# A change to a kernel

A Trainium2 kernel in raw Bass. Each change is traced through the code before it is run; then its result is given, and at the end why.

## The inputs

The reference program's inputs, by name, type and shape:

~~~text
x: float32 [6250, 64]
src: int32 [200000]
dst: int32 [200000]
edge_type_16: int32 [200000]
edge_type_32: int32 [200000]
L0_gnn_weight: float32 [16, 64, 64]
L1_gnn_basis: float32 [30, 64, 64]
L1_gnn_coeff: float32 [32, 30]
L1_gnn_self_weight: float32 [64, 64]
L1_gnn_bias: float32 [64]
~~~

## The kernel

This version passes the check below. Parts that the changes do not touch are left out, as marked.

~~~python
import concourse.bass as bass
from concourse import mybir
from contextlib import ExitStack
def two_layer_gnn_kernel(nc, x, src, dst, type16, type32, weight0, basis, coeff, self_weight, bias, out):
    f32, i32, bf16 = mybir.dt.float32, mybir.dt.int32, mybir.dt.bfloat16
    ALU, ACT, AX = mybir.AluOpType, mybir.ActivationFunctionType, mybir.AxisListType
    N, D = x.shape
    E = src.shape[0]
    R = (weight0.shape[0], coeff.shape[0])
    NB = basis.shape[0]
    P = 128
    D1 = D + 1
    TT = 50
    NP = N // TT
    assert NP * TT == N and NP <= P
    CH = 10
    NCH = TT // CH
    CP = CH // 2
    GT = 16
    GE = GT * P
    G = -(-E // GE)
    assert G % 2 == 0
    LASTE = E - (G - 1) * GE
    LASTT = -(-LASTE // P)
    REST = -LASTE % P
    NW = P // GT
    KEYS = [NW * R[l] for l in range(2)]
    COLS = 128
    HALVES = [KEYS[l] // COLS for l in range(2)]
    RC = COLS // NW
    M = [D1, D]
    MP = [D1, 2 * D]
    assert HALVES == [1, 2]
    BANKT = 4
    UNITS = GT // BANKT
    PICKS = [2, 2]
    SPAN = P
    MAXW = (N - 1) // NW + 1
    MAXV = (N - 1) // SPAN + 1
    VBITS = MAXV.bit_length()
    ROW = 80
    NO_EDGE = -1000000
    EPS = 1e-5
    table = [nc.dram_tensor(f"table{l}", (P * TT, D), f32, kind="Internal").ap() for l in range(2)]
    table_v = [table[l].rearrange("(p t) f -> p (t f)", p=P) for l in range(2)]
    x_v = x.rearrange("(p t) f -> p (t f)", t=TT)
    out_v = out.rearrange("(p t) f -> p (t f)", t=TT)
    ctx = ExitStack()
    with ctx:
        def sb(name, shape, dt=f32):
            return ctx.enter_context(nc.sbuf_tensor(name, shape, dt))
        def sem(name):
            return ctx.enter_context(nc.semaphore(name))
        def sems(name):
            return [sem(f"{name}{l}") for l in range(2)]
        xs = sb("xs", [P, TT, D])
        h = sb("h", [P, TT, D])
        h3 = sb("h3", [P, TT, 3, D], bf16)
        scratch = sb("scratch", [P, max(D * D, TT * D)])
        bas = scratch[0:NB, 0:D * D]
        hT = scratch[:, 0:TT * D].rearrange("p (j n) -> p j n", n=P)
        rest = scratch[:, 0:TT * D].rearrange("p (t f) -> p t f", f=D)
        sends = scratch[:, :].bitcast(bf16)[:, 0:TT * P].rearrange("p (t e) -> p t e", e=P)
        srcB = sb("srcB", [P, P], i32)
        offset = sb("offset", [P, P], bf16)
        first = sb("first", [P, 1])
        iotaT = sb("iotaT", [P, TT, 8], bf16)
        accT = sb("accT", [D1, P * TT])
        W = [sb("W0", [D1, R[0], D1]), sb("W1", [P, RC, D])]
        selfW = sb("selfW", [P, P])
        biasB = sb("biasB", [P, 1, D])
        srcT = sb("srcT", [P, G, GT])
        keyT = [sb(f"keyT{l}", [P, G + 1, GT]) for l in range(2)]
        gath = sb("gath", [P, 2, GT, ROW])
        idx = sb("idx", [P, 2, GT], i32)
        onehot = sb("onehot", [P, 2, 2048])
        agg = sb("agg", [P, RC, GT, NW])
        natx = sb("natx", [P, 2048])
        keyw = sb("keyw", [P, GT])
        iotaK = [sb(f"iotaK{l}", [P, HALVES[l], RC, NW]) for l in range(2)]
        iotaS = sb("iotaS", [P, SPAN])
# ... lines 82 to 86 left out
        ident = sb("ident", [P, P])
        rep = sb("rep", [GT, P])
        rowf = sb("rowf", [1, 3, P])
        rows = sb("rows", [1, 3, P], i32)
        BASE, WINS, SPANS = range(3)
        COUNTS = 1
        tmin = sb("tmin", [P, GT])
        tmax = sb("tmax", [P, GT])
        trel = sb("trel", [P, GT])
        tminT = sb("tminT", [GT, P])
        gm = sb("gm", [P, 8])
        GMIN, GMAX, GW, GV = range(4)
        gi = sb("gi", [P, 2], i32)
        gj = sb("gj", [P, 2], i32)
        lane = sb("lane", [P, 1], i32)
        lane8i = sb("lane8i", [P, 1], i32)
        lane8 = sb("lane8", [P, 1])
        coT = sb("coT", [NB, R[1]])
# ... lines 105 to 110 left out
        sq = sb("sq", [P, CH, D])
        rdeg = sb("rdeg", [P, TT])
        nat = [onehot[0:G, 0, :], agg[0:G, :, :, :].rearrange("p r c n -> p (r c n)"), onehot[0:G, 1, :],
               natx[0:G, :]]
        nat_i = [t.bitcast(i32) for t in nat]
        SRC, DST, T16, T32 = range(4)
        hot_v = [onehot[:, :, :].rearrange("p a n -> p (a n)")[:, 0:GT * KEYS[l]]
                 .rearrange("p (c k) -> p c k", c=GT) for l in range(2)]
        ps = ctx.enter_context(nc.psum_tensor("ps", [P, 8, 512], f32))
        ps_flat = ps[:, :, :].rearrange("p b n -> p (b n)")
        ps_y = [ps[:, 4, 0:M[l]] for l in range(2)]
        ps_acc = [ps[0:M[l], 5, 0:SPAN] for l in range(2)]
        ps_out = [ps[:, 2 * i:2 * i + 2, 0:480].rearrange("p b (t n) -> p b t n", n=96) for i in range(2)]
        ps_hT = [ps_flat[:, (4 + 2 * i) * 512:(4 + 2 * i) * 512 + CP * P] for i in range(2)]
        ps_self = ps_flat[:, 0:TT * D]
        ps_pick = ps[:, 6, 0:3 * D]
        ps_rel = ps[0:GT, 6, 0:G]
        ps_slot = ps[:, 6, P:P + G]
        ps_rows = ps[0:1, 7, 0:3 * P]
        accT_t = accT[:, :].rearrange("d (p t) -> d t p", t=TT)
        s_pad = sem("s_pad")
        s_xzero = [sem("s_xzero_first"), sem("s_xzero_rest")]
        s_x = [sem("s_x_first"), sem("s_x_rest")]
        s_src = sem("s_src")
        s_edges = sem("s_edges")
        s_wzero = sem("s_wzero")
        s_w = sem("s_w")
        s_basis = sem("s_basis")
# ... lines 139 to 158 left out
        s_w1ps = sem("s_w1ps")
        s_w1 = sem("s_w1")
        s_eps = sem("s_eps")
        s_table = sem("s_table")
        s_ln, s_centered, s_sq = sems("s_ln"), sems("s_centered"), sems("s_sq")
        s_var, s_std, s_h = sems("s_var"), sems("s_std"), sems("s_h")
        s_store = sems("s_store")
        s_hTps, s_hT, s_selfps, s_self = [sem(n) for n in ("s_hTps", "s_hT", "s_selfps", "s_self")]
        s_idx = sems("s_idx")
        s_gath = [[[sem(f"s_gath{l}{b}{u}") for u in range(UNITS)] for b in range(2)] for l in range(2)]
        s_group = sems("s_group")
        s_hi, s_rest, s_mid, s_lo = sems("s_hi"), sems("s_rest"), sems("s_mid"), sems("s_lo")
        s_srcB, s_offset, s_sends = sems("s_srcB"), sems("s_offset"), sems("s_sends")
        s_pickps, s_picked = sems("s_pickps"), sems("s_picked")
        s_keyw = sems("s_keyw")
        s_hot = sems("s_hot")
        s_tiles = sems("s_tiles")
        s_agg = sems("s_agg")
        s_yps = sems("s_yps")
        s_y = sems("s_y")
        s_slotw = sems("s_slotw")
        s_slotv = sems("s_slotv")
        s_slothot = sems("s_slothot")
        s_spanstep = sems("s_spanstep")
        s_span = sems("s_span")
        s_acc = sems("s_acc")
        s_keypad = sem("s_keypad")
        s_rowf = sem("s_rowf")
        s_zeroed, s_outps, s_outev = sems("s_zeroed"), sems("s_outps"), sems("s_outev")
        s_xsum = sem("s_xsum")
        s_base = sem("s_base")
# ... lines 190 to 192 left out
            def __init__(self, eng, s):
                self.eng, self.s, self.n = eng, s, 0
            def step(self, ins):
                self.n += 1
                ins.then_inc(self.s, 1)
                self.eng.wait_ge(self.s, self.n)
        def chunk(t, c):
            return t[:, c * CH:(c + 1) * CH, :]
        class Count:
            def __init__(self, eng, name, high):
                self.eng, self.reg, self.high = eng, eng.alloc_register(name), high
            def zero(self):
                self.eng.reg_mov(self.reg, 0)
            def add(self, n):
                self.eng.reg_add(self.reg, self.reg, n)
            def value(self):
                return self.eng.snap(self.reg, min_val=0, max_val=self.high)
        def group_counts(eng, g):
            both = eng.value_load(rows[0:1, COUNTS, bass.ds(g, 1)], min_val=0, max_val=MAXW << VBITS | MAXV)
            wins = eng.snap(both >> VBITS, min_val=1, max_val=MAXW)
            spans = eng.snap(both & ((1 << VBITS) - 1), min_val=1, max_val=MAXV)
            return wins, spans
        def gathers(l, g, b, u):
            if b == 0 and u == UNITS - 1:
                return (g >> 1) * (16 * (BANKT - PICKS[l])) + 16 * BANKT
            if isinstance(g, int) and g == G - 1:
                return 16 * (BANKT * (G // 2 - 1) + min(max(LASTT - u * BANKT, 0), BANKT))
            return ((g - b) >> 1) * (16 * BANKT) + 16 * BANKT
        block = ctx.enter_context(nc.Block())
        @block.sync
        def _(sp):
            for i, (t0, t1) in enumerate(((0, CH), (CH, TT))):
                for p0, p1 in ((0, 96), (96, 112), (112, NP)):
                    if p0 == 96:
                        sp.wait_ge(s_xzero[i], 1)
                    sp.dma_start(xs[p0:p1, t0:t1, :].rearrange("p t f -> p (t f)"), x_v[p0:p1, t0 * D:t1 * D])\
                      .then_inc(s_x[i], 16)
            sp.wait_ge(s_pad, 4)
            for a, arr, s in ((DST, dst, s_edges), (T16, type16, s_edges), (T32, type32, s_edges)):
                t = nat_i[a]
                sp.dma_start(t[0:96, :], arr[0:96 * GE].rearrange("(g e) -> g e", e=GE)).then_inc(s, 16)
                sp.dma_start(t[96:G - 1, :], arr[96 * GE:(G - 1) * GE].rearrange("(g e) -> g e", e=GE))\
                  .then_inc(s, 16)
                sp.dma_start(t[G - 1:G, 0:LASTE], arr[(G - 1) * GE:E].rearrange("(g e) -> g e", g=1))\
                  .then_inc(s, 16)
            for e0, e1 in ((LASTE, LASTE + REST), (LASTE + REST, GE)):
                if e1 > e0:
                    sp.dma_start(nat_i[DST][G - 1:G, e0:e1], dst[E - (e1 - e0):E].rearrange("(g e) -> g e", g=1))\
                      .then_inc(s_edges, 16)
            for l in range(2):
                for c in range(NCH):
                    sp.wait_ge(s_h[l], c + 1)
                    sp.dma_start(table_v[l][:, c * (CH * D):(c + 1) * (CH * D)],
                                 chunk(h, c).rearrange("p t f -> p (t f)")).then_inc(s_store[l], 16)
                with sp.Fori(0, G // 2 - 1) as i:
                    for b in range(PICKS[l]):
                        sp.wait_ge(s_offset[l], i * PICKS[l] + (b + 1))
                        sp.dma_start(srcB[:, :], src[bass.ds(i * (2 * GE) + (2 * GE + (GT - PICKS[l] + b) * P), P)]
                                     .rearrange("(a e) -> a e", a=1).broadcast_to([P, P])).then_inc(s_srcB[l], 16)
            for c in range(NCH):
                sp.wait_ge(s_final, c + 1)
                for p0, p1 in ((0, 112), (112, NP)):
                    sp.dma_start(out_v[p0:p1, c * (CH * D):(c + 1) * (CH * D)],
                                 h[p0:p1, c * CH:(c + 1) * CH, :].rearrange("p t f -> p (t f)"))\
                      .then_inc(s_out, 16)
            sp.wait_ge(s_out, 32 * NCH)
        @block.gpsimd
        def _(pool):
            nc.gpsimd.memset(xs[96:P, CH:TT, :], 0.0).then_inc(s_xzero[1], 1)
            pool.wait_ge(s_xzero[1], 1)
            nc.gpsimd.memset(W[0][:, :, :], 0.0).then_inc(s_wzero, 1)
            nc.gpsimd.memset(selfW[:, :], 0.0).then_inc(s_wzero, 1)
            nc.gpsimd.memset(ident[:, :], 0.0).then_inc(s_id0, 1)
            nc.gpsimd.memset(rep[:, :], 1.0).then_inc(s_id0, 1)
            pool.wait_ge(s_id0, 2)
            nc.gpsimd.affine_select(out=ident[:, :], in_=ident[:, :], compare_op=ALU.not_equal, fill=1.0, base=0,
                                    pattern=[[-1, P]], channel_multiplier=1).then_inc(s_ident, 1)
            nc.gpsimd.affine_select(out=rep[:, :], in_=rep[:, :], compare_op=ALU.is_ge, fill=0.0, base=0,
                                    pattern=[[1, P]], channel_multiplier=-NW).then_inc(s_rep, 1)
            pool.wait_ge(s_rep, 1)
            nc.gpsimd.affine_select(out=rep[:, :], in_=rep[:, :], compare_op=ALU.is_ge, fill=0.0, base=NW - 1,
                                    pattern=[[-1, P]], channel_multiplier=NW).then_inc(s_rep, 1)
            nc.gpsimd.iota(lane[:, :], [[0, 1]], base=0, channel_multiplier=1).then_inc(s_lane, 1)
            for l in range(2):
                nc.gpsimd.iota(iotaK[l][:, :, :, :], [[RC, HALVES[l]], [1, RC], [R[l], NW]], base=0, channel_multiplier=0,
                               allow_small_or_imprecise_dtypes=True).then_inc(s_const, 1)
            nc.gpsimd.iota(iotaS[:, :], [[1, SPAN]], base=0, channel_multiplier=0,
                           allow_small_or_imprecise_dtypes=True).then_inc(s_const, 1)
            nc.gpsimd.iota(iotaT[:, :, :], [[1, TT], [0, 8]], base=0, channel_multiplier=0,
                           allow_small_or_imprecise_dtypes=True).then_inc(s_const, 1)
            nc.gpsimd.iota(first[:, :], [[0, 1]], base=0, channel_multiplier=-TT,
                           allow_small_or_imprecise_dtypes=True).then_inc(s_const, 1)
            nc.gpsimd.memset(gath[:, :, :, :], 1.0).then_inc(s_const, 1)
            pool.wait_ge(s_const, 6)
            nc.gpsimd.memset(accT[:, :], 0.0).then_inc(s_zeroed[0], 1)
            for l in range(2):
                if l == 1:
                    for c in range(NCH):
                        pool.wait_ge(s_outps[0], c + 1)
                        nc.gpsimd.memset(accT_t[:, c * CH:(c + 1) * CH, :], 0.0).then_inc(s_zeroed[1], 1)
                def gather_group(b, tiles):
                    for c in range(tiles):
                        nc.gpsimd.indirect_dma_start(
                            out=gath[:, b, c, 0:D], out_offset=None, in_=table[l],
                            in_offset=bass.IndirectOffsetOnAxis(ap=idx[:, b, c:c + 1], axis=0))\
                            .then_inc(s_gath[l][b][c // BANKT], 16)
                pool.wait_ge(s_store[l], 16 * NCH)
                for b in range(2):
                    pool.wait_ge(s_idx[l], b + 1)
                    gather_group(b, GT)
                def gather_again(g, b, tiles):
                    pool.wait_ge(s_group[l], g - 1)
                    pool.wait_ge(s_idx[l], g + 1)
                    pool.sem_inc(s_issue, 1)
                    gather_group(b, tiles)
                with pool.Fori(1, G // 2 - 1) as i:
                    for b in range(2):
                        gather_again(i * 2 + b, b, GT - PICKS[l] if b == 0 else GT)
                gather_again(G - 2, 0, GT - PICKS[l])
                gather_again(G - 1, 1, LASTT)
        @block.scalar
        def _(act):
            act.dma_start(bas, basis.rearrange("b i o -> b (i o)")).then_inc(s_basis, 16)
            act.dma_start(co[:, :], coeff).then_inc(s_basis, 16)
            act.wait_ge(s_pad, 1)
            act.dma_start(nat_i[SRC][0:96, :], src[0:96 * GE].rearrange("(g e) -> g e", e=GE)).then_inc(s_src, 16)
            act.dma_start(nat_i[SRC][96:G - 1, :], src[96 * GE:(G - 1) * GE].rearrange("(g e) -> g e", e=GE))\
               .then_inc(s_src, 16)
# ... lines 321 to 333 left out
            def spread(l, c):
                act.wait_ge(s_centered[l], c + 1)
                nc.scalar.activation(sq[:, :, :], chunk(h, c), ACT.Square).then_inc(s_sq[l], 1)
                act.wait_ge(s_var[l], c + 1)
                nc.scalar.activation(std[:, :], var[:, :], ACT.Sqrt, bias=eps[:, :], scale=1.0 / D)\
                    .then_inc(s_std[l], 1)
# ... lines 340 to 343 left out
            act.wait_ge(s_cops, 1)
            nc.scalar.activation(coT[:, :], ps[0:NB, 4, 0:R[1]], ACT.Copy).then_inc(s_coT, 1)
            spread(0, 2)
            act.wait_ge(s_srcps, 1)
# ... lines 348 to 351 left out
            for l in range(2):
                if l == 1:
                    for b in range(2):
                        for u in range(UNITS):
                            act.wait_ge(s_gath[0][b][u], gathers(0, G - 2 + b, b, u))
                def senders(g, b, first=False):
                    if not first:
                        for u in range(UNITS):
                            act.wait_ge(s_gath[l][b][u], gathers(l, g - 2, b, u))
                    nc.scalar.activation(idx[:, b, :], srcT[:, bass.ds(g, 1), :].rearrange("p a c -> p (a c)"),
                                         ACT.Copy).then_inc(s_idx[l], 1)
                def aggregates(g):
                    wins, spans = group_counts(act, g)
                    with act.Fori(0, wins):
                        k = act_wins.value()
                        for u in range(UNITS):
                            if u == 0:
                                act.wait_ge(s_y[l], k + 1)
                            act.wait_ge(s_tiles[l], k * UNITS + (u + 1))
                            nc.scalar.activation(agg[0:MP[l], :, u * BANKT:(u + 1) * BANKT, :]
                                                 .rearrange("p r c n -> p c r n"),
                                                 ps[0:MP[l], u, :].rearrange("p (c r n) -> p c r n", c=BANKT, r=RC),
                                                 ACT.Copy).then_inc(s_agg[l], 1)
                        act_wins.add(1)
                        act_spans.add(spans)
                act.sem_inc(s_offset[l], 1)
                act.wait_ge(s_srcT, 1)
                for b in range(2):
                    senders(b, b, first=True)
                if l == 0:
                    act.wait_ge(s_w1ps, 1)
                    nc.scalar.activation(W[1][:, :, :], ps_flat[:, 2048:2048 + D * RC]
                                         .rearrange("i (o r) -> i r o", r=RC), ACT.Copy).then_inc(s_w1, 1)
                    for k, bank in enumerate((0, 4)):
                        act.wait_ge(s_keyps, k + 1)
                        nc.scalar.activation(keyT[k][:, 0:G, :], ps_flat[:, bank * 512:bank * 512 + GT * P]
                                             .rearrange("p (c g) -> p g c", c=GT)[:, 0:G, :], ACT.Copy)\
                            .then_inc(s_keyT, 1)
                    act.wait_ge(s_keyT, 2)
                    act.wait_ge(s_rows, 3)
                else:
                    def take_hT(c):
                        act.wait_ge(s_hTps, c + 1)
                        nc.scalar.activation(hT[:, c * CP:(c + 1) * CP, :],
                                             ps_hT[c % 2].rearrange("p (j n) -> p j n", j=CP), ACT.Copy)\
                            .then_inc(s_hT, 1)
# ... lines 398 to 401 left out
                    take_hT(NCH - 2)
                    take_hT(NCH - 1)
                act.wait_ge(s_h[l], NCH)
                nc.scalar.activation(h3[:, :, 0, :], h[:, :, :], ACT.Copy).then_inc(s_hi[l], 1)
                for c in range(NCH):
                    act.wait_ge(s_rest[l], c + 1)
                    nc.scalar.activation(chunk(h3, c)[:, :, 1, :], chunk(rest, c), ACT.Copy).then_inc(s_mid[l], 1)
                act.sem_inc(s_agg[l], UNITS)
                act_wins.zero()
                act_spans.zero()
                with act.Fori(0, G // 2 - 1) as i:
                    for b in range(2):
                        if b < PICKS[l]:
                            pick = i * PICKS[l] + b
                            act.wait_ge(s_srcB[l], pick * 16 + 16)
                            act.wait_ge(s_sends[l], pick + 1)
                            nc.scalar.activation(offset[:, :], srcB[:, :], ACT.Identity, bias=first[:, :])\
                                .then_inc(s_offset[l], 1)
                        aggregates(i * 2 + b)
                        senders(i * 2 + (b + 2), b)
                for g in range(G - 2, G):
                    aggregates(g)
        @block.tensor
        def _(pe):
            pe_wins = Count(pe, "pe_wins", MAXW * G)
            pe_spans = Count(pe, "pe_spans", MAXW * MAXV * G)
            def turn_edges(a, bank, done):
                for c in range(GT):
                    last = nc.tensor.transpose(ps_flat[:, bank * 512 + c * P:bank * 512 + c * P + G],
                                               nat[a][:, c * P:(c + 1) * P], ident[0:G, 0:G])
                last.then_inc(done, 1)
            pe.wait_ge(s_ident, 1)
            pe.wait_ge(s_srcf, 1)
            turn_edges(SRC, 0, s_srcps)
            pe.wait_ge(s_basis, 32)
            nc.tensor.transpose(ps[0:NB, 4, 0:R[1]], co[:, :], ident[0:R[1], 0:R[1]]).then_inc(s_cops, 1)
            pe.wait_ge(s_coT, 1)
            bas_v = bas.rearrange("b (i o) -> b o i", o=D)
            for o in range(D):
                for half in range(2):
                    last = nc.tensor.matmul(ps_flat[half * D:(half + 1) * D, 2048 + o * RC:2048 + (o + 1) * RC],
                                            bas_v[:, o, :], coT[:, half * RC:(half + 1) * RC], start=True, stop=True)
            last.then_inc(s_w1ps, 1)
            pe.wait_ge(s_keys, 1)
            pe.wait_ge(s_srcT, 1)
            turn_edges(T16, 0, s_keyps)
            pe.wait_ge(s_gm, 1)
            nc.tensor.transpose(ps_rel, trel[0:G, :], ident[0:G, 0:G]).then_inc(s_tminps, 1)
            for j, a in enumerate((GMIN, GW, GV)):
                last = nc.tensor.matmul(ps_rows[:, j * P:j * P + G], gm[0:G, a:a + 1], ident[0:G, 0:G],
                                        start=True, stop=True)
            last.then_inc(s_rowps, 1)
            pe.wait_ge(s_tminT, 1)
            pe.wait_ge(s_rep, 2)
            nc.tensor.matmul(ps_slot, rep[:, :], tminT[:, 0:G], start=True, stop=True).then_inc(s_tminps, 1)
            pe.wait_ge(s_keys, 2)
            pe.wait_ge(s_w1, 1)
# ... lines 459 to 462 left out
            def turn_sums(l, c):
                if c == 0:
                    pe.wait_ge(s_acc[l], pe_spans.value() + 1)
                if c >= 2:
                    pe.wait_ge(s_outev[l], c - 1)
                for t in range(CH):
                    last = nc.tensor.transpose(ps_out[c % 2][:, t // 5, t % 5, 0:D1], accT_t[:, c * CH + t, :],
                                               ident[0:D1, 0:D1])
                last.then_inc(s_outps[l], 1)
            def turn_h(c):
                pe.wait_ge(s_h[1], c + 1)
                if c >= 2:
                    pe.wait_ge(s_hT, c - 1)
                for j in range(CP):
                    t = c * CH + 2 * j
                    last = nc.tensor.transpose(ps_hT[c % 2][:, j * P:(j + 1) * P],
                                               h[:, t:t + 2, :].rearrange("p t f -> p (t f)"), ident[:, :])
                last.then_inc(s_hTps, 1)
            for l in range(2):
                if l == 1:
                    for c in range(NCH):
                        turn_sums(0, c)
                        if c >= 2:
                            turn_h(c - 2)
                    turn_h(NCH - 2)
                    turn_h(NCH - 1)
                    pe.wait_ge(s_hT, NCH)
                    pe.wait_ge(s_outev[0], NCH)
                    for j in range(TT // 2):
                        last = nc.tensor.matmul(ps_self[:, j * P:(j + 1) * P], hT[:, j, :], selfW[:, :],
                                                start=True, stop=True)
                    last.then_inc(s_selfps, 1)
                    pe.wait_ge(s_self, 1)
                def pick_rows(pick):
                    pe.wait_ge(s_sends[l], pick + 2)
                    pe.wait_ge(s_picked[l], pick + 1)
                    for t in range(TT):
                        last = nc.tensor.matmul(ps_pick, sends[:, t, :], h3[:, t, :, :].rearrange("p a f -> p (a f)"),
                                                start=(t == 0), stop=(t == TT - 1))
                    last.then_inc(s_pickps[l], 1)
                def sum_group(g, b, pick=None):
                    wins, spans = group_counts(pe, g)
                    with pe.Fori(0, wins) as w:
                        k = pe_wins.value()
                        for c in range(GT):
                            u, i = divmod(c, BANKT)
                            if i == 0:
                                pe.wait_ge(s_gath[l][b][u], gathers(l, g, b, u))
                                if b == 0 and u == UNITS - 1:
                                    pe.wait_ge(s_picked[l], (g >> 1) * PICKS[l] + 1)
                                pe.wait_ge(s_agg[l], k * UNITS + (u + 1))
                                pe.wait_ge(s_hot[l], k * UNITS + (u + 1))
                            for half in range(HALVES[l]):
                                last = nc.tensor.matmul(ps[half * D:half * D + M[l], u, i * COLS:(i + 1) * COLS],
                                                        gath[:, b, c, 0:M[l]],
                                                        hot_v[l][:, c, half * COLS:(half + 1) * COLS],
                                                        start=True, stop=True)
                            if i == BANKT - 1:
                                last.then_inc(s_tiles[l], 1)
                        pe.wait_ge(s_agg[l], k * UNITS + 2 * UNITS)
                        pe.wait_ge(s_y[l], k + 1)
                        for r in range(RC):
                            last = nc.tensor.matmul(ps_y[l], agg[0:MP[l], r, :, :].rearrange("i c n -> i (c n)"),
                                                    W[l][:, r, :], start=(r == 0), stop=(r == RC - 1))
                        last.then_inc(s_yps[l], 1)
                        with pe.If(w + 1 >= wins):
                            pe.sem_inc(s_group[l], 1)
                            if pick is not None:
                                pick_rows(pick)
                        with pe.Fori(0, spans):
                            a = pe_spans.value()
                            pe.wait_ge(s_y[l], k + 2)
                            pe.wait_ge(s_slothot[l], a + 1)
                            nc.tensor.matmul(ps_acc[l], y[:, 0:M[l]], slothot[:, :], start=True, stop=True)\
                                .then_inc(s_span[l], 1)
                            pe_spans.add(1)
                        pe_wins.add(1)
                pe_wins.zero()
                pe_spans.zero()
                with pe.Fori(0, G // 2 - 1) as i:
                    for b in range(2):
                        sum_group(i * 2 + b, b, i * PICKS[l] + b if b < PICKS[l] else None)
                sum_group(G - 2, 0)
                sum_group(G - 1, 1)
            for c in range(NCH):
                turn_sums(1, c)
        @block.vector
        def _(dve):
            nc.vector.memset(eps[:, :], EPS).then_inc(s_eps, 1)
            nc.vector.memset(xs[96:P, 0:CH, :], 0.0).then_inc(s_xzero[0], 1)
            for a in (SRC, DST, T16, T32):
                nc.vector.memset(nat_i[a][96:G, LASTE:GE], NO_EDGE if a in (T16, T32) else 0).then_inc(s_pad, 1)
            dve.wait_ge(s_wzero, 1)
            nc.vector.memset(W[0][D:D1, :, D:D1], 1.0).then_inc(s_wzero, 1)
# ... lines 557 to 560 left out
            def wide(v):
                return v[:, :].rearrange("p (t a) -> p t a", a=1).broadcast_to([P, CH, D])
            def center(l, c):
                if l == 1:
                    x4 = chunk(xs, c).rearrange("p (b t) f -> p b t f", b=2)
                    dve.wait_ge(s_outps[0], c + 1)
                    nc.vector.tensor_tensor(x4, x4, ps_out[c % 2][:, :, :, 0:D], ALU.add).then_inc(s_xsum, 1)
                    nc.vector.tensor_scalar(rdeg[:, c * CH:(c + 1) * CH]
                                            .rearrange("p (b t a) -> p b t a", b=2, a=1),
                                            ps_out[c % 2][:, :, :, D:D1], 1.0, None, ALU.max).then_inc(s_outev[0], 1)
                    dve.wait_ge(s_xsum, c + 1)
                ln[l].step(nc.vector.tensor_reduce(out=sums[:, :], in_=chunk(xs, c), axis=AX.X, op=ALU.add))
                nc.vector.scalar_tensor_tensor(chunk(h, c), wide(sums), -1.0 / D, chunk(xs, c), ALU.mult, ALU.add)\
                    .then_inc(s_centered[l], 1)
            def variance(l, c):
                dve.wait_ge(s_sq[l], c + 1)
                nc.vector.tensor_reduce(out=var[:, :], in_=sq[:, :, :], axis=AX.X, op=ALU.add)\
                    .then_inc(s_var[l], 1)
            def scale(l, c):
                dve.wait_ge(s_std[l], c + 1)
                ln[l].step(nc.vector.reciprocal(rstd[:, :], std[:, :]))
                nc.vector.scalar_tensor_tensor(chunk(h, c), chunk(h, c), 0.0, wide(rstd), ALU.max, ALU.mult)\
                    .then_inc(s_h[l], 1)
            ln = [Chain(dve, s_ln[l]) for l in range(2)]
            def layernorm(l):
                for c in range(NCH):
                    if l == 0 and c < 2:
                        dve.wait_ge(s_xzero[c], 1)
                        dve.wait_ge(s_x[c], 48)
                    center(l, c)
                    if c > 0:
                        scale(l, c - 1)
                    variance(l, c)
                scale(l, NCH - 1)
            layernorm(0)
            def tiles(t):
                return t.rearrange("g (c p) -> g c p", p=P)
# ... lines 598 to 604 left out
            def keys(l, a):
                nc.vector.scalar_tensor_tensor(nat[a], nat[DST], float(R[l]), nat_i[a], ALU.mult, ALU.add)\
                    .then_inc(s_keys, 1)
# ... lines 608 to 615 left out
            for j, n in enumerate((NW, SPAN)):
                setup.step(nc.vector.tensor_scalar(gj[0:G, j:j + 1], gi[0:G, j:j + 1], n.bit_length() - 1, None,
                                                   ALU.arith_shift_right))
            nc.vector.tensor_scalar(gm[0:G, GW:GV + 1], gj[0:G, :], 1.0, None, ALU.add).then_inc(s_gm, 1)
            keys(1, T32)
            dve.wait_ge(s_lane, 1)
# ... lines 622 to 630 left out
            nc.vector.scalar_tensor_tensor(rows[:, COUNTS, 0:G], rowf[:, WINS, 0:G], float(1 << VBITS),
                                           rowf[:, SPANS, 0:G], ALU.mult, ALU.add).then_inc(s_rows, 1)
            dve.wait_ge(s_tminps, 2)
            nc.vector.tensor_scalar(slot[:, :], ps_slot, lane8[:, :], None, ALU.add).then_inc(s_rows, 1)
            for l in range(2):
                if l == 1:
# ... lines 637 to 648 left out
                def build_onehot(u):
                    nc.vector.tensor_tensor(
                        hot_v[l][:, u * BANKT:(u + 1) * BANKT, :],
                        iotaK[l][:, :, :, :].rearrange("p (a h) r n -> p a (h r n)", a=1)
                        .broadcast_to([P, BANKT, KEYS[l]]),
                        keyw[:, u * BANKT:(u + 1) * BANKT].rearrange("p (c a) -> p c a", a=1)
                        .broadcast_to([P, BANKT, KEYS[l]]), ALU.is_equal).then_inc(s_hot[l], 1)
                nc.vector.tensor_copy(keyw[:, :], keyT[l][:, 0, :]).then_inc(s_keyw[l], 1)
                dve.wait_ge(s_keyw[l], 1)
                for u in range(UNITS):
                    build_onehot(u)
                if l == 1:
                    dve.wait_ge(s_selfps, 1)
                    xf = xs[:, :, :].rearrange("p t f -> p (t f)")
                    nc.vector.tensor_tensor(xf, xf, ps_self, ALU.add).then_inc(s_self, 1)
                dve.wait_ge(s_w1, 1)
                dve.wait_ge(s_hi[l], 1)
                for c in range(NCH):
                    nc.vector.tensor_tensor(chunk(rest, c), chunk(h, c), chunk(h3, c)[:, :, 0, :], ALU.subtract)\
                        .then_inc(s_rest[l], 1)
                for c in range(NCH):
                    dve.wait_ge(s_mid[l], c + 1)
                    nc.vector.tensor_tensor(chunk(h3, c)[:, :, 2, :], chunk(rest, c), chunk(h3, c)[:, :, 1, :],
                                            ALU.subtract).then_inc(s_lo[l], 1)
                dve.wait_ge(s_lo[l], NCH)
                dve.sem_inc(s_sends[l], 1)
                dve.sem_inc(s_picked[l], 1)
                def build_sends(pick):
                    dve.wait_ge(s_offset[l], pick + 2)
                    nc.vector.tensor_tensor(sends.rearrange("p t (k e) -> p t k e", e=8),
                                            offset[:, :].rearrange("p (a k e) -> p a k e", a=1, e=8)
                                            .broadcast_to([P, TT, P // 8, 8]),
                                            iotaT[:, :, :].rearrange("p t (a e) -> p t a e", a=1)
                                            .broadcast_to([P, TT, P // 8, 8]), ALU.is_equal).then_inc(s_sends[l], 1)
                def take_picked(pick, b):
                    dve.wait_ge(s_pickps[l], pick + 1)
                    nc.vector.tensor_reduce(out=gath[:, 0, GT - PICKS[l] + b, 0:D],
                                            in_=ps_pick.rearrange("p (a f) -> p f a", a=3), axis=AX.X, op=ALU.add)\
                        .then_inc(s_picked[l], 1)
                dve.wait_ge(s_zeroed[l], (1, NCH)[l])
                dve.sem_inc(s_acc[l], 1)
                def add_group(g):
                    wins, spans = group_counts(dve, g)
                    base = dve.value_load(rows[0:1, BASE, bass.ds(g, 1)], min_val=0, max_val=N - 1)
                    dve.wait_ge(s_slotw[l], dve_wins.value() + g + 1)
                    nc.vector.tensor_copy(slotw[:, :], slot[:, bass.ds(g, 1)]).then_inc(s_slotw[l], 1)
                    with dve.Fori(0, wins) as w:
                        k = dve_wins.value()
                        dve.wait_ge(s_slotw[l], k + g + 2)
                        dve.wait_ge(s_spanstep[l], dve_spans.value() + 1)
                        nc.vector.tensor_copy(slotv[:, :], slotw[:, :]).then_inc(s_slotv[l], 1)
                        dve.wait_ge(s_slotv[l], k + 1)
                        nc.vector.tensor_scalar(slotw[:, :], slotw[:, :], float(NW), None, ALU.add)\
                            .then_inc(s_slotw[l], 1)
                        dve.wait_ge(s_hot[l], k * UNITS + UNITS)
                        with dve.If(w + 1 < wins):
                            nc.vector.tensor_scalar(keyw[:, :], keyw[:, :], float(-KEYS[l]), None, ALU.add)\
                                .then_inc(s_keyw[l], 1)
                        with dve.Else():
                            nc.vector.tensor_copy(keyw[:, :], keyT[l][:, bass.ds(g + 1, 1), :]
                                                  .rearrange("p a c -> p (a c)")).then_inc(s_keyw[l], 1)
                        dve.wait_ge(s_keyw[l], k + 2)
                        for u in range(UNITS):
                            dve.wait_ge(s_tiles[l], k * UNITS + (u + 1))
                            build_onehot(u)
                        dve.wait_ge(s_yps[l], k + 1)
                        nc.vector.tensor_copy(y[:, 0:M[l]], ps_y[l]).then_inc(s_y[l], 1)
                        with dve.Fori(0, spans) as v:
                            a = dve_spans.value()
                            dve.wait_ge(s_spanstep[l], a + 1)
                            nc.vector.tensor_scalar(slothot[:, :], iotaS[:, :], slotv[:, :], None, ALU.is_equal)\
                                .then_inc(s_slothot[l], 1)
                            dve.wait_ge(s_slothot[l], a + 1)
                            nc.vector.tensor_scalar(slotv[:, :], slotv[:, :], float(-SPAN), None, ALU.add)\
                                .then_inc(s_spanstep[l], 1)
                            dve.wait_ge(s_span[l], a + 1)
                            dve.wait_ge(s_acc[l], a + 1)
                            start = nc.s_assert_within(
                                base + v * SPAN, 0, N - 1,
                                skip_runtime_bounds_check_because="it is at most the group's largest receiver")
                            win = accT[0:M[l], bass.ds(start, SPAN)]
                            nc.vector.tensor_tensor(win, win, ps_acc[l], ALU.add).then_inc(s_acc[l], 1)
                            dve_spans.add(1)
                        dve_wins.add(1)
                with dve.Fori(0, G // 2 - 1) as i:
                    for b in range(2):
                        if b < PICKS[l]:
                            build_sends(i * PICKS[l] + b)
                        add_group(i * 2 + b)
                        if b < PICKS[l]:
                            take_picked(i * PICKS[l] + b, b)
                if l == 1:
                    nc.vector.reciprocal(rdeg[:, :], rdeg[:, :]).then_inc(s_base, 1)
                    dve.wait_ge(s_self, 1)
                    dve.wait_ge(s_w, 64)
                    nc.vector.tensor_tensor(xs[:, :, :], xs[:, :, :], biasB[:, :, :].broadcast_to([P, TT, D]), ALU.add)\
                        .then_inc(s_base, 1)
                for g in range(G - 2, G):
                    add_group(g)
            dve.wait_ge(s_base, 2)
            dve.wait_ge(s_store[1], 16 * NCH)
            for c in range(NCH):
                dve.wait_ge(s_outps[1], c + 1)
                nc.vector.tensor_tensor(chunk(h, c).rearrange("p (b t) f -> p b t f", b=2),
                                        ps_out[c % 2][:, :, :, 0:D],
                                        rdeg[:, c * CH:(c + 1) * CH].rearrange("p (b t a) -> p b t a", b=2, a=1)
                                        .broadcast_to([P, 2, 5, D]), ALU.mult).then_inc(s_outev[1], 1)
                dve.wait_ge(s_outev[1], c + 1)
                nc.vector.tensor_tensor(chunk(h, c), chunk(h, c), chunk(xs, c), ALU.add).then_inc(s_final, 1)
_INS = ["x", "src", "dst", "edge_type_16", "edge_type_32", "L0_gnn_weight", "L1_gnn_basis", "L1_gnn_coeff",
        "L1_gnn_self_weight", "L1_gnn_bias"]
def kernel(**inputs):
# ... lines 761 to 766 left out
    for name in _INS:
        a = np.ascontiguousarray(inputs[name])
        arrays[f"in_{name}"] = a
        args.append(nc.dram_tensor(f"in_{name}", a.shape, mb.dt.from_np(a.dtype), kind="ExternalInput").ap())
    shape = arrays["in_x"].shape
    args.append(nc.dram_tensor("out_x", shape, mb.dt.float32, kind="ExternalOutput").ap())
    two_layer_gnn_kernel(nc, *args)
    r = run_bass_kernel_spmd(nc, [arrays], core_ids=[0])
    return r.results[0]["out_x"]
~~~

## The check

Each version is built for the chip and then run in the instruction-level simulator with its race detector on. The run must end, and the outputs must be finite and agree with the reference within bounds. A version can fail by a data race, a semaphore race, a deadlock, NaN or inf, wrong values, a read of memory that it has not written, or a refusal by the build. The simulator fills memory that was never written with NaN and refuses most reads of bytes that still belong to an earlier tile.

## Change 1, to the kernel above

~~~diff
--- before.py
+++ after.py
@@ -33,7 +33,8 @@
     assert HALVES == [1, 2]
     BANKT = 4
     UNITS = GT // BANKT
-    PICKS = [2, 2]
+    PICKS_IN = [(2, 1), (2, 1)]
+    PICKS = [sum(n) for n in PICKS_IN]
     SPAN = P
     MAXW = (N - 1) // NW + 1
     MAXV = (N - 1) // SPAN + 1
@@ -56,13 +57,14 @@
         xs = sb("xs", [P, TT, D])
         h = sb("h", [P, TT, D])
         h3 = sb("h3", [P, TT, 3, D], bf16)
-        scratch = sb("scratch", [P, max(D * D, TT * D)])
+        scratch = sb("scratch", [P, max(D * D, TT * D, TT * P)])
         bas = scratch[0:NB, 0:D * D]
         hT = scratch[:, 0:TT * D].rearrange("p (j n) -> p j n", n=P)
         rest = scratch[:, 0:TT * D].rearrange("p (t f) -> p t f", f=D)
-        sends = scratch[:, :].bitcast(bf16)[:, 0:TT * P].rearrange("p (t e) -> p t e", e=P)
-        srcB = sb("srcB", [P, P], i32)
-        offset = sb("offset", [P, P], bf16)
+        sends = [scratch[:, :].bitcast(bf16)[:, m * TT * P:(m + 1) * TT * P].rearrange("p (t e) -> p t e", e=P)
+                 for m in range(2)]
+        srcB = sb("srcB", [P, 2, P], i32)
+        offset = sb("offset", [P, 2, P], bf16)
         first = sb("first", [P, 1])
         iotaT = sb("iotaT", [P, TT, 8], bf16)
         accT = sb("accT", [D1, P * TT])
@@ -123,7 +125,7 @@
         ps_out = [ps[:, 2 * i:2 * i + 2, 0:480].rearrange("p b (t n) -> p b t n", n=96) for i in range(2)]
         ps_hT = [ps_flat[:, (4 + 2 * i) * 512:(4 + 2 * i) * 512 + CP * P] for i in range(2)]
         ps_self = ps_flat[:, 0:TT * D]
-        ps_pick = ps[:, 6, 0:3 * D]
+        ps_pick = [ps[:, 6 + m, 0:3 * D] for m in range(2)]
         ps_rel = ps[0:GT, 6, 0:G]
         ps_slot = ps[:, 6, P:P + G]
         ps_rows = ps[0:1, 7, 0:3 * P]
@@ -168,7 +170,8 @@
         s_gath = [[[sem(f"s_gath{l}{b}{u}") for u in range(UNITS)] for b in range(2)] for l in range(2)]
         s_group = sems("s_group")
         s_hi, s_rest, s_mid, s_lo = sems("s_hi"), sems("s_rest"), sems("s_mid"), sems("s_lo")
-        s_srcB, s_offset, s_sends = sems("s_srcB"), sems("s_offset"), sems("s_sends")
+        s_srcB = [[sem(f"s_srcB{l}{m}") for m in range(2)] for l in range(2)]
+        s_offset, s_sends = sems("s_offset"), sems("s_sends")
         s_pickps, s_picked = sems("s_pickps"), sems("s_picked")
         s_keyw = sems("s_keyw")
         s_hot = sems("s_hot")
@@ -218,6 +221,12 @@
             if isinstance(g, int) and g == G - 1:
                 return 16 * (BANKT * (G // 2 - 1) + min(max(LASTT - u * BANKT, 0), BANKT))
             return ((g - b) >> 1) * (16 * BANKT) + 16 * BANKT
+        def picks_in(l, i, b):
+            before = sum(PICKS_IN[l][:b])
+            return [(i * PICKS[l] + (before + m), m, GT - PICKS[l] + before + m) for m in range(PICKS_IN[l][b])]
+        def loads_of(l, i, b, m):
+            uses = [n > m for n in PICKS_IN[l]]
+            return i * sum(uses) + sum(uses[:b + 1])
         block = ctx.enter_context(nc.Block())
         @block.sync
         def _(sp):
@@ -245,10 +254,12 @@
                     sp.dma_start(table_v[l][:, c * (CH * D):(c + 1) * (CH * D)],
                                  chunk(h, c).rearrange("p t f -> p (t f)")).then_inc(s_store[l], 16)
                 with sp.Fori(0, G // 2 - 1) as i:
-                    for b in range(PICKS[l]):
-                        sp.wait_ge(s_offset[l], i * PICKS[l] + (b + 1))
-                        sp.dma_start(srcB[:, :], src[bass.ds(i * (2 * GE) + (2 * GE + (GT - PICKS[l] + b) * P), P)]
-                                     .rearrange("(a e) -> a e", a=1).broadcast_to([P, P])).then_inc(s_srcB[l], 16)
+                    for b in range(2):
+                        for pick, m, tile in picks_in(l, i, b):
+                            sp.wait_ge(s_offset[l], pick + (1 - m))
+                            sp.dma_start(srcB[:, m, :], src[bass.ds(i * (2 * GE) + (2 * GE + tile * P), P)]
+                                         .rearrange("(a e) -> a e", a=1).broadcast_to([P, P]))\
+                              .then_inc(s_srcB[l][m], 16)
             for c in range(NCH):
                 sp.wait_ge(s_final, c + 1)
                 for p0, p1 in ((0, 112), (112, NP)):
@@ -411,11 +422,10 @@
                 act_spans.zero()
                 with act.Fori(0, G // 2 - 1) as i:
                     for b in range(2):
-                        if b < PICKS[l]:
-                            pick = i * PICKS[l] + b
-                            act.wait_ge(s_srcB[l], pick * 16 + 16)
-                            act.wait_ge(s_sends[l], pick + 1)
-                            nc.scalar.activation(offset[:, :], srcB[:, :], ACT.Identity, bias=first[:, :])\
+                        for pick, m, tile in picks_in(l, i, b):
+                            act.wait_ge(s_srcB[l][m], loads_of(l, i, b, m) * 16)
+                            act.wait_ge(s_sends[l], pick + (1 - m))
+                            nc.scalar.activation(offset[:, m, :], srcB[:, m, :], ACT.Identity, bias=first[:, :])\
                                 .then_inc(s_offset[l], 1)
                         aggregates(i * 2 + b)
                         senders(i * 2 + (b + 2), b)
@@ -493,14 +503,14 @@
                                                 start=True, stop=True)
                     last.then_inc(s_selfps, 1)
                     pe.wait_ge(s_self, 1)
-                def pick_rows(pick):
+                def pick_rows(pick, m):
                     pe.wait_ge(s_sends[l], pick + 2)
-                    pe.wait_ge(s_picked[l], pick + 1)
+                    pe.wait_ge(s_picked[l], pick + (1 - m))
                     for t in range(TT):
-                        last = nc.tensor.matmul(ps_pick, sends[:, t, :], h3[:, t, :, :].rearrange("p a f -> p (a f)"),
+                        last = nc.tensor.matmul(ps_pick[m], sends[m][:, t, :], h3[:, t, :, :].rearrange("p a f -> p (a f)"),
                                                 start=(t == 0), stop=(t == TT - 1))
                     last.then_inc(s_pickps[l], 1)
-                def sum_group(g, b, pick=None):
+                def sum_group(g, b, picks=()):
                     wins, spans = group_counts(pe, g)
                     with pe.Fori(0, wins) as w:
                         k = pe_wins.value()
@@ -527,8 +537,8 @@
                         last.then_inc(s_yps[l], 1)
                         with pe.If(w + 1 >= wins):
                             pe.sem_inc(s_group[l], 1)
-                            if pick is not None:
-                                pick_rows(pick)
+                            for pick, m, tile in picks:
+                                pick_rows(pick, m)
                         with pe.Fori(0, spans):
                             a = pe_spans.value()
                             pe.wait_ge(s_y[l], k + 2)
@@ -541,7 +551,7 @@
                 pe_spans.zero()
                 with pe.Fori(0, G // 2 - 1) as i:
                     for b in range(2):
-                        sum_group(i * 2 + b, b, i * PICKS[l] + b if b < PICKS[l] else None)
+                        sum_group(i * 2 + b, b, picks_in(l, i, b))
                 sum_group(G - 2, 0)
                 sum_group(G - 1, 1)
             for c in range(NCH):
@@ -673,17 +683,17 @@
                 dve.wait_ge(s_lo[l], NCH)
                 dve.sem_inc(s_sends[l], 1)
                 dve.sem_inc(s_picked[l], 1)
-                def build_sends(pick):
+                def build_sends(pick, m):
                     dve.wait_ge(s_offset[l], pick + 2)
-                    nc.vector.tensor_tensor(sends.rearrange("p t (k e) -> p t k e", e=8),
-                                            offset[:, :].rearrange("p (a k e) -> p a k e", a=1, e=8)
+                    nc.vector.tensor_tensor(sends[m].rearrange("p t (k e) -> p t k e", e=8),
+                                            offset[:, m, :].rearrange("p (a k e) -> p a k e", a=1, e=8)
                                             .broadcast_to([P, TT, P // 8, 8]),
                                             iotaT[:, :, :].rearrange("p t (a e) -> p t a e", a=1)
                                             .broadcast_to([P, TT, P // 8, 8]), ALU.is_equal).then_inc(s_sends[l], 1)
-                def take_picked(pick, b):
+                def take_picked(pick, m, tile):
                     dve.wait_ge(s_pickps[l], pick + 1)
-                    nc.vector.tensor_reduce(out=gath[:, 0, GT - PICKS[l] + b, 0:D],
-                                            in_=ps_pick.rearrange("p (a f) -> p f a", a=3), axis=AX.X, op=ALU.add)\
+                    nc.vector.tensor_reduce(out=gath[:, 0, tile, 0:D],
+                                            in_=ps_pick[m].rearrange("p (a f) -> p f a", a=3), axis=AX.X, op=ALU.add)\
                         .then_inc(s_picked[l], 1)
                 dve.wait_ge(s_zeroed[l], (1, NCH)[l])
                 dve.sem_inc(s_acc[l], 1)
@@ -732,11 +742,11 @@
                         dve_wins.add(1)
                 with dve.Fori(0, G // 2 - 1) as i:
                     for b in range(2):
-                        if b < PICKS[l]:
-                            build_sends(i * PICKS[l] + b)
+                        for pick, m, tile in picks_in(l, i, b):
+                            build_sends(pick, m)
                         add_group(i * 2 + b)
-                        if b < PICKS[l]:
-                            take_picked(i * PICKS[l] + b, b)
+                        for pick, m, tile in picks_in(l, i, b):
+                            take_picked(pick, m, tile)
                 if l == 1:
                     nc.vector.reciprocal(rdeg[:, :], rdeg[:, :]).then_inc(s_base, 1)
                     dve.wait_ge(s_self, 1)
~~~

### Trace

1. The diff, hunk by hunk.
 - `PICKS_IN = [(2, 1), (2, 1)]`, so `PICKS` goes from [2, 2] to [3, 3]. It feeds `gathers`, the gather counts, and the `s_picked` wait in `sum_group`.
 - `scratch` grows; `sends` becomes two bf16 slots; `srcB` and `offset` gain a slot dimension.
 - `ps_pick` becomes two PSUM views, banks 6 and 7.
 - `s_srcB` becomes one semaphore per layer and slot.
 - New helpers: `picks_in` and `loads_of`.
 - sync: source loads go per (pick, slot, tile), waiting on `s_offset`.
 - scalar: `offset[:, m, :]` is written under new waits on `s_srcB` and `s_sends`.
 - tensor: `pick_rows(pick, m)`, looped inside the `If`.
 - vector: `build_sends(pick, m)` and `take_picked(pick, m, tile)`, looped before and after `add_group`.

2. Helpers by hand. `picks_in(l, 0, 0)` gives (0, 0, 13) and (1, 1, 14); `picks_in(l, 0, 1)` gives (2, 0, 15). For i=1 the picks are 3, 4 and 5 with the same slots and tiles. `loads_of` for slot 0 has uses [True, True], so it gives 1, 2, then 3, 4. For slot 1, uses are [True, False], so it gives 1, then 2. Times 16, these match the number of loads issued to each slot's semaphore. Only `s_srcB[l][0]` is touched when b=1.

3. Sizes. `hT` viewed with n=P and written from pairs of D columns gives D=64. `TT * P` is 6400 floats, 25600 bytes, against 4096 floats before: 9216 bytes more. `srcB` adds 512 and `offset` 256. Is there room? Taking G at its ceiling of 128, the large printed tensors are xs and h 25600, h3 19200, scratch 25600, accT 25600, W 8256, srcT and keyT 24704, gath 10240, onehot 16384, agg and natx 16384. These make 171968 bytes, and the smaller printed ones about 13000. The omitted declarations (lines 82 to 86 and 105 to 110) are partly left out, but the printed uses of `slot`, `slothot`, `y`, `co` and the statistics are small. About 187000 stands well below the roughly 208 KiB the Trainium skill's SBUF page gives as usable.

4. Overlaps in `scratch`. `sends[0]` covers floats 0 to 3199 and `sends[1]` floats 3200 to 6399. `rest` and `hT` lie in 0 to 3199, so only `bas` (0 to 4095) meets `sends[1]`. Can `build_sends(1, 1)` overwrite `bas` early? PE reads `bas` before `s_w1ps`, ACT waits for that before incrementing `s_w1`, and vector executes `dve.wait_ge(s_w1, 1)` ahead. That line settles it. Each slot starts at a multiple of 12800 bytes, aligned for bf16, and both inputs of the compare start at partition 0.

5. `srcB` reuse. `act.sem_inc(s_offset[l], 1)` seeds 1. Loads wait on `pick + (1 - m)`:
 - pick 0: 1; pick 1: 1; both at once, into different slots and semaphores.
 - pick 2, slot 0: 3, reached after offsets 0 and 1. Slot 0 was read by offset 0.
 - pick 3, slot 0: 4, reached after offset 2, the last reader.
 - pick 4, slot 1: 4, while its last reader, offset 1, brought the value to 3.
 In general pick 3i+1 needs offset 3i-2 complete and waits for value 3i+1, which follows offset 3i-1. So no slot is overwritten under a reader, and no two loads sharing a semaphore are in flight together, the hazard the DMA page describes.

6. `offset` reuse on ACT. `s_sends` is seeded 1 by vector. Waits: pick 0 on 1, pick 1 on 1, pick 2 on 3 (both earlier builds complete), pick 3 on 4, pick 4 on 4. The last build to read slot 1 before pick 4 is build 1, value 3. All suffice. Vector waits for `pick + 2` before reading: 2 for pick 0, 3 for pick 1, exactly that pick's ACT increment, since ScalarE is strict FIFO.

7. `sends[m]` reuse. Build 2 overwrites slot 0 after `take_picked(0)` and `take_picked(1)`, which wait `s_pickps` 1 and 2, so PE has finished reading. Build 3 follows `take_picked(2)`; build 4 follows it too. PE waits `s_sends >= pick + 2`, which covers its own build.

8. PSUM. Who else uses bank 7? `ps_rows`, the bank-4 edge turn (four banks, 4 to 7) and `ps_hT[1]` (640 columns from bank 6).
 - In layer 0, pick 1 needs offset 1, which ACT issues after `act.wait_ge(s_keyT, 2)` and `act.wait_ge(s_rows, 3)`. The reads of `ps_rows` itself are left out, but the printed `s_rows` update that writes `rows[:, COUNTS, 0:G]` depends on `rowf`.
 - In layer 1, `pe.wait_ge(s_hT, NCH)` precedes the loop.
 - Tiles use banks 0 to 3, `ps_y` 4, `ps_acc` 5, so nothing in the loop meets bank 7.
 192 floats fit one bank, and `start` there clears only its own bank's bits.

9. Reuse of banks 6 and 7 between PE and vector. PE waits `s_picked >= pick + (1 - m)`, seed 1: pick 0 on 1, pick 1 on 1, pick 2 on 3 (picks 0 and 1 taken), pick 3 on 4, pick 4 on 4 (pick 1 taken at 3). Banks 6 and 7 are different banks. No collision follows.

10. Deadlock question: `take_picked(0)` comes only after `add_group(0)`, which needs PE's spans after both picks. Does pick 1 need pick 0 taken? Its wait is 1, the seed, so PE continues. Pick 2 waits 3 in group 1, when vector has already left group 0. ACT issues offsets 0 and 1 before `aggregates(0)`, and vector builds both before `add_group(0)`. For a middle trip i, pick 3i waits 3i+1 on `s_picked`; take 3i-1 gives exactly that. No cycle.

11. Gather counts. Groups 2 onward in buffer 0 gather 13 tiles: unit 3 gets one, tile 12. `gathers` at u=3 gives (g>>1)*16 + 64: 64 for g=0, 80 for g=2, and (G/2-1)*16 + 64 at the end, matching the DMAs. Tiles 13, 14 and 15 come from `take_picked`. Group 2 unit 3 waits `s_picked >= 4`, meaning all three takes. The last loop trip, i = G/2-2, supplies group G-2; its DMA offset is 2(i+1)GE + tile*128, inside `src`.

12. WAR on `gath[:, 0, 13..15]`: the take waits on PE's pick matmuls, issued after all group-g tile matmuls of the last window. TensorE matmuls complete in program order, so the old rows are finished with. Gathers write only columns 0:D of tiles 0 to 12 then, so they do not meet these writes. The initial 16-tile gather was waited for by PE before.

13. Increments: `s_offset` comes from ACT alone, `s_sends` and `s_picked` from vector alone, `s_pickps` from PE alone; each loop's consecutive increments are in engine order. The multiplier 3 in `i * PICKS[l]` is new among printed register expressions; the Trainium skill does not say anything against it, and no printed line refuses it.

14. Weighing: no fault was followed to a failure. The riskiest new access is PE's write of bank 7 for the second pick without waiting for the first take; `ps_pick[m]` in separate banks plus `pe.wait_ge(s_picked[l], pick + (1 - m))` closes it. The forecast is a pass, with register expressions and omitted lines as the remaining doubt.

Verdict before the run: it passes the check (chance of passing: 88 in 100).

### Result

The version passed the check.

## Why change 1 passed

A near version failed with a semaphore race:

~~~text
SemaphoreRace: Activation (I-859) waits for semaphore $180 s_srcB0 >= 16, which can be met by SP (I-98) (incremented it to 16) and also by SP (I-104) (incremented it to 32): on hardware the wait may pass after either.
~~~

From that version to this one:

~~~diff
--- before.py
+++ after.py
@@ -171,5 +171,6 @@
         s_group = sems("s_group")
         s_hi, s_rest, s_mid, s_lo = sems("s_hi"), sems("s_rest"), sems("s_mid"), sems("s_lo")
-        s_srcB, s_offset, s_sends = sems("s_srcB"), sems("s_offset"), sems("s_sends")
+        s_srcB = [[sem(f"s_srcB{l}{m}") for m in range(2)] for l in range(2)]
+        s_offset, s_sends = sems("s_offset"), sems("s_sends")
         s_pickps, s_picked = sems("s_pickps"), sems("s_picked")
         s_keyw = sems("s_keyw")
@@ -224,4 +225,7 @@
             before = sum(PICKS_IN[l][:b])
             return [(i * PICKS[l] + (before + m), m, GT - PICKS[l] + before + m) for m in range(PICKS_IN[l][b])]
+        def loads_of(l, i, b, m):
+            uses = [n > m for n in PICKS_IN[l]]
+            return i * sum(uses) + sum(uses[:b + 1])
         block = ctx.enter_context(nc.Block())
         @block.sync
@@ -256,5 +260,5 @@
                             sp.dma_start(srcB[:, m, :], src[bass.ds(i * (2 * GE) + (2 * GE + tile * P), P)]
                                          .rearrange("(a e) -> a e", a=1).broadcast_to([P, P]))\
-                              .then_inc(s_srcB[l], 16)
+                              .then_inc(s_srcB[l][m], 16)
             for c in range(NCH):
                 sp.wait_ge(s_final, c + 1)
@@ -420,5 +424,5 @@
                     for b in range(2):
                         for pick, m, tile in picks_in(l, i, b):
-                            act.wait_ge(s_srcB[l], pick * 16 + 16)
+                            act.wait_ge(s_srcB[l][m], loads_of(l, i, b, m) * 16)
                             act.wait_ge(s_sends[l], pick + (1 - m))
                             nc.scalar.activation(offset[:, m, :], srcB[:, m, :], ACT.Identity, bias=first[:, :])\
~~~

The easiest place to break was the completion count of the source loads. Sync now issues the loads of picks 0 and 1 back to back: both wait for `pick + (1 - m)`, which is 1, met by the single `act.sem_inc(s_offset[l], 1)`. Two DMAs are therefore in flight at once.

What keeps it right is `.then_inc(s_srcB[l][m], 16)` with `act.wait_ge(s_srcB[l][m], loads_of(l, i, b, m) * 16)`. Each slot has its own semaphore, and the next load into a slot waits until ACT has used the previous one: pick 3 needs `s_offset` at 4, reached only after pick 2's activation, itself behind its own load wait.

The near version put both loads on `s_srcB[l]` and waited for `pick * 16 + 16`. Its message says the wait on `s_srcB0 >= 16` can be met by two SP instructions, I-98 and I-104, likely the loads of picks 0 and 1. A count of 16 then did not show which slot had landed. The rule comes from the message and from the Trainium skill's DMA page: engines finish independently, and two DMAs in flight on one semaphore can fill each other's count.

On a chip. No chip run of this version is shown, and a pass in the simulator leaves that open.

The trace in hindsight. Step 5 decided it: it paired the two initial loads with separate semaphores and showed that no two loads sharing one are in flight. Steps 2, 6, 9 and 10 recount correctly: slot 0 loads are 1, 2, 3, 4, and pick 2 waits for 3.

Step 3's printed sum recounts too: `xs` and `h` are 12800 bytes each, 25600 together, and the list makes 171968 bytes. The step's own 13000 more gives about 185000, so its 187000 leaves about 2000 for the left-out declarations and stands about 26000 under the limit of about 208 KiB.

The result settles for the build the space that the left-out declarations take, and the register-expression doubt of step 13. Steps 3 and 8 leaned partly on left-out lines.

To carry over. When a change lets two DMAs be in flight into two slots, check that each slot has its own completion semaphore or that a wait on a shared one counts every load in flight on it, and that a slot's next load waits for the use of its previous one.
